# A change to a kernel

A Trainium2 kernel in raw Bass. Each change is traced through the code before it is run; then its result is given, and at the end why.

## The inputs

From the reference program:

~~~python
kernel_name = 'mk_conv_attn_hybrid_d2_conv_nhwc256_r2_813df9'
~~~

The reference program's inputs, by name, type and shape:

~~~text
x: float32 [2, 32, 32, 128]
L0_conv_qkv_w: float32 [128, 384]
L0_conv_qkv_b: float32 [384]
L0_conv_rpb: float32 [8, 13, 13]
L0_conv_proj_w: float32 [128, 128]
L0_conv_proj_b: float32 [128]
L0_conv_g1_w: float32 [128, 32]
L0_conv_g1_b: float32 [32]
L0_conv_g2_w: float32 [32, 1]
L0_conv_g2_b: float32 [1]
L0_conv_ln_g: float32 [128]
L0_conv_ln_b: float32 [128]
L1_attn_Wt: float32 [128, 32]
L1_attn_Wx: float32 [128, 32]
L1_attn_bh: float32 [32]
L1_attn_Wa: float32 [32, 1]
L1_attn_ba: float32 [1]
L1_ffn_gate_w: float32 [128, 8]
L1_ffn_gate_b: float32 [8]
L1_ffn_w1: float32 [8, 128, 512]
L1_ffn_b1: float32 [8, 512]
L1_ffn_w2: float32 [8, 512, 128]
L1_ffn_b2: float32 [8, 128]
~~~

## The kernel

This version passes the check below. Parts that the changes do not touch are left out, as marked.

~~~python
from contextlib import ExitStack
import numpy as np
import concourse.bass as bass
from concourse import mybir
F32 = mybir.dt.float32
I32 = mybir.dt.int32
U32 = mybir.dt.uint32
ALU = mybir.AluOpType
ACT = mybir.ActivationFunctionType
AX = mybir.AxisListType.X
P = 128
B, HT, WD, C = 2, 32, 32, 128
NT = B * HT * WD
L = HT * WD
ROWS = P // WD
NB = NT // P
BPI = NB // B
KW_ = 7
HALO = KW_ // 2
NH, HD = 8, 16
HP = 32
NG = 4
TOP, INNER, BOTTOM = range(3)
KEY_ROWS = (ROWS + 4, ROWS + 2 * HALO, ROWS + 4)
KEYS = tuple(rows * WD for rows in KEY_ROWS)
KMAX = KEYS[INNER]
CHUNKS = tuple(-(-k // P) for k in KEYS)
PW = CHUNKS[INNER] * P
VB = 12
NR = 2 * NB
U = 32
GH = C // 4
QPG = P // U
CH = 8
NE, FF = 8, 512
FC = FF // P
CAP = -(-5 * NT // (4 * NE))
TILES = NE * CAP // P
HALF = CAP - 2 * P
REC = 272
NOWHERE = 1e6
T = NB * CH
BIG = 1e30
FLT_MAX = float(np.finfo(np.float32).max)
SCALE = float(HD) ** -0.5
_COLS = [("wqe", C), ("wqo", C), ("wk", C), ("wv", C), ("g1w", GH), ("bqe", 1), ("bqo", 1), ("bk", 1),
# ... lines 47 to 54 left out
CST_COLS = _n
CST_FIRST = CST["bg1"][0]
def kind_of(j):
    return TOP if j % BPI == 0 else BOTTOM if j % BPI == BPI - 1 else INNER
def first_key(j):
    img, at = divmod(j, BPI)
    return img * L + (0, (ROWS * at - HALO) * WD, L - KEYS[BOTTOM])[kind_of(j)]
def value_block(j, c):
    img, at = divmod(j, BPI)
# ... lines 64 to 67 left out
def chunks_before(rho):
    return sum(CHUNKS[kind_of(p // 2)] for p in range(rho))
def tiles_of(e):
    k = e // 2 * 5
    return range(k, k + 2) if e % 2 == 0 else range(k + 2, k + 5)
def parts_of(e):
    k = e // 2 * 5
    if e % 2 == 0:
        return ((k, 0, 0, P), (k + 1, 0, P, P), (k + 2, 0, 2 * P, HALF))
    return ((k + 2, HALF, 0, HALF), (k + 3, 0, HALF, P), (k + 4, 0, HALF + P, P))
class Chain:
    def __init__(self, eng, sem):
        self.eng, self.sem, self.n = eng, sem, 0
    def __call__(self, instruction):
        self.n += 1
        instruction.then_inc(self.sem, 1)
        self.eng.wait_ge(self.sem, self.n)
    def end(self):
        self.eng.sem_clear(self.sem)
        self.n = 0
# ... lines 88 to 101 left out
def program(nc, cst_d, xT_d, x_d, top_d, inner_d, bottom_d, w1_d, w2_d, b2_d, xbuf_d, out_d):
    with ExitStack() as ctx:
        def sb(name, shape, dt=F32):
            return ctx.enter_context(nc.sbuf_tensor(name, shape, dt))
        def sem(name):
            return ctx.enter_context(nc.semaphore(name))
        cst = sb("cst", [P, CST_COLS])
        def c_(name, lo=0, hi=None):
            a, b = CST[name]
            return cst[:, a + lo:(a + hi if hi is not None else b)]
# ... lines 112 to 119 left out
        arena = sb("arena", [P, 23552])
        q_par = [qT, arena[:, 0:NT]]
        o = NT
        vals = arena[:, o:o + B * VB * NH * HP].rearrange("p (n h d) -> p n h d", n=B * VB, h=NH)
        o += B * VB * NH * HP
        btab = []
        for k in KEYS:
            btab.append(arena[:, o:o + NH * k].rearrange("p (h k) -> p h k", h=NH))
            o += NH * k
        nlog = [arena[:, o + i * NG * KMAX:o + (i + 1) * NG * KMAX].rearrange("p (g k) -> p g k", g=NG)
                for i in range(2)]
        o += 2 * NG * KMAX
        prob = [arena[:, o + i * NG * PW:o + (i + 1) * NG * PW].rearrange("p (g k) -> p g k", g=NG)
                for i in range(2)]
        o += 2 * NG * PW
        pts = [arena[:, o + i * NG * PW:o + (i + 1) * NG * PW].rearrange("p (c k) -> p c k", c=PW // P)
               for i in range(2)]
        w1 = arena[:, 0:NE * FF].rearrange("p (e f) -> p e f", e=NE)
        w2 = arena[:, NE * FF:2 * NE * FF].rearrange("p (e c d) -> p e c d", e=NE, c=FC)
        o = 2 * NE * FF
        ring = [arena[:, o + i * QPG * L:o + (i + 1) * QPG * L].rearrange("p (c j) -> p c j", c=QPG)
                for i in range(3)]
        b2w = arena[:, o + 3 * QPG * L:o + 3 * QPG * L + TILES * C].rearrange("p (n c) -> p n c", n=TILES)
        xe = arena[:, o:o + TILES * REC].rearrange("p (n c) -> p n c", n=TILES)
        o += TILES * REC
        xeT = arena[:, o:o + NE * CAP]
        o += NE * CAP
        h = [arena[:, o + i * FC * CAP:o + (i + 1) * FC * CAP].rearrange("p (c k) -> p c k", c=FC) for i in range(2)]
        o += 2 * FC * CAP
        assert o <= 2 * NE * FF + 3 * QPG * L
        ots = [sb(f"ots{i}", [P, 2 * P]) for i in range(2)]
        otn = [sb(f"otn{i}", [P, 2 * P]) for i in range(2)]
        mn = [sb(f"mn{i}", [P, NG]) for i in range(2)]
        rz = sb("rz", [P, NH])
# ... lines 154 to 158 left out
        gt = sb("gt", [P, NB])
        k4 = sb("k4", [P, NT])
        q4 = sb("q4", [P, B * L // QPG])
        pm = sb("pm", [P, L])
# ... lines 163 to 183 left out
        lge = sb("lge", [P, TILES, NE])
        zg = sb("zg", [P, TILES])
        prb = sb("prb", [P, TILES])
        dest = sb("dest", [P, TILES], U32)
        ye = sb("ye", [P, TILES, C])
        high = sb("high", [P, 3, C])
        low = sb("low", [P, 3, C])
        fill = sb("fill", [P, 3, C])
        good = sb("good", [P, 3, C], U32)
        ps = ctx.enter_context(nc.psum_tensor("ps", [P, 8 * 512], F32))
        def bank(i, lo=0, hi=512):
            return ps[:, 512 * i + lo:512 * i + hi]
        ld_cst, ld_rest, ld_x, ld_w = sem("ld_cst"), sem("ld_rest"), sem("ld_x"), sem("ld_w")
# ... lines 197 to 208 left out
        kp_done = sem("kp_done")
        pool_sums, dve_sums, h_ready, h_used = sem("pool_sums"), sem("dve_sums"), sem("h_ready"), sem("h_used")
        least_ready, pm_ready = sem("least_ready"), sem("pm_ready")
        mt_done, mt_ready, pvm_done = sem("mt_done"), sem("mt_ready"), sem("pvm_done")
        t2_ready, xn_ready, xnT_done, xnT_ready = sem("t2_ready"), sem("xn_ready"), sem("xnT_done"), sem("xnT_ready")
        lg_done, oh_ready, cum_done, slot_ready = sem("lg_done"), sem("oh_ready"), sem("cum_done"), sem("slot_ready")
        blank_ready, blank_st, ld_b2 = sem("blank_ready"), sem("blank_st"), sem("ld_b2")
        t2_st = [sem(f"t2_st{i}") for i in range(2)]
        scattered = [sem(f"scattered{i}") for i in range(2)]
        ld_xe = [sem(f"ld_xe{i}") for i in range(NE // 2)]
        xeT_done, xeT_ready = sem("xeT_done"), sem("xeT_ready")
        w1_done, ha_ready, hd_ready = sem("w1_done"), sem("ha_ready"), sem("hd_ready")
        w2_done, ye_ready, y_out = sem("w2_done"), sem("ye_ready"), sem("y_out")
        ge_ready, prb_ready, b2w_ready, dest_ready = sem("ge_ready"), sem("prb_ready"), sem("b2w_ready"), sem("dest_ready")
        out_st = sem("out_st")
        dve_chain = sem("dve_chain")
        def act_turned(rho, c):
            return chunks_before(rho) - rho + (1 if c == 0 else 2)
        def turn_bank(rho, c):
            return 4 + (chunks_before(rho) + c) % 2
        def slot_bank(k):
            k %= 5
            return bank(6, k * P, (k + 1) * P) if k < 2 else bank(7, (k - 2) * P, (k - 1) * P)
        block = ctx.enter_context(nc.Block())
        @block.sync
        def _(sp):
            sp.dma_start(cst[:, 0:CST_FIRST], cst_d[:, 0:CST_FIRST]).then_inc(ld_cst, 16)
            for i in range(2):
                sp.dma_start(xT[:, i * 512:(i + 1) * 512], xT_d[:, i * 512:(i + 1) * 512]).then_inc(ld_xT[i], 16)
            sp.dma_start(btab[TOP].rearrange("p h k -> p (h k)"), top_d).then_inc(ld_tab[TOP], 16)
            for i in range(2, 4):
                sp.dma_start(xT[:, i * 512:(i + 1) * 512], xT_d[:, i * 512:(i + 1) * 512]).then_inc(ld_xT[i], 16)
            sp.dma_start(cst[:, CST_FIRST:CST_COLS], cst_d[:, CST_FIRST:CST_COLS]).then_inc(ld_rest, 16)
            sp.dma_start(btab[INNER].rearrange("p h k -> p (h k)"), inner_d).then_inc(ld_tab[INNER], 16)
            sp.dma_start(x_all[:, :, :], x_d.rearrange("(n p) c -> p n c", p=P)).then_inc(ld_x, 16)
            sp.dma_start(btab[BOTTOM].rearrange("p h k -> p (h k)"), bottom_d).then_inc(ld_tab[BOTTOM], 16)
            sp.wait_ge(blank_ready, 1)
            sp.dma_start(xbuf_d.rearrange("(n p) c -> p n c", p=P),
                         rec[0][:, None, :].broadcast_to([P, TILES, REC])).then_inc(blank_st, 16)
            sp.wait_ge(pv_done, NR)
            sp.dma_start(w1, w1_d.rearrange("p (e f) -> p e f", e=NE)).then_inc(ld_w, 16)
            sp.dma_start(w2, w2_d.rearrange("p (e c d) -> p e c d", e=NE, c=FC)).then_inc(ld_w, 16)
            sp.dma_start(b2w, b2_d.rearrange("p (n c) -> p n c", n=TILES)).then_inc(ld_b2, 16)
            for i in range(NB):
                sp.wait_ge(t2_ready, i + 1)
                sp.dma_start(out_d[i * P:(i + 1) * P, :], rec[i % 2][:, C:2 * C]).then_inc(t2_st[i % 2], 16)
            sp.wait_ge(h_used, T)
            for i in range(2):
                sp.wait_ge(scattered[i], 16 * NB // 2)
            for q in range(NE // 2):
                n = TILES // (NE // 2)
                src = xbuf_d[q * n * P:(q + 1) * n * P, :].rearrange("(n p) c -> p n c", p=P)
                sp.dma_start(xe[:, q * n:(q + 1) * n, :], src).then_inc(ld_xe[q], 16)
            sp.wait_ge(out_st, 16 * TILES)
            for i in range(2):
                sp.wait_ge(t2_st[i], 16 * NB // 2)
        @block.gpsimd
        def _(pool):
            nc.gpsimd.memset(vals[:, :, :, HD:HD + 1], 1.0)
            nc.gpsimd.memset(vals[:, :, :, HD + 1:HP], 0.0)
            for t in prob:
                last = nc.gpsimd.memset(t[:, :, KMAX:PW], 0.0)
            last.then_inc(pads_ready, 1)
            nc.gpsimd.memset(x_one[:, :, C:C + 1], 1.0)
            for t in rec:
                nc.gpsimd.memset(t[:, 0:2 * C + NE], 0.0)
                last = nc.gpsimd.memset(t[:, 2 * C + NE:REC], NOWHERE)
            last.then_inc(blank_ready, 1)
            def key_query_sums(t):
                i, s = divmod(t, CH)
                img = i // BPI
                if t == 0:
                    pool.wait_ge(n_ready, NG * NR)
                    pool.wait_ge(k4_ready, 2)
                    pool.wait_ge(q4_ready, 1)
                elif t == 1:
                    pool.wait_ge(p_ready, NG * NR)
                elif t == 2:
                    pool.wait_ge(pt_done, chunks_before(NR))
                else:
                    pool.wait_ge(h_used, t - 2)
                if t == BPI * CH:
                    pool.wait_ge(k4_ready, 4)
                    pool.wait_ge(q4_ready, 2)
                for c in range(3):
                    n = L if c < 2 else L // 2
                    m = i * U + c * CH + s
                    last = nc.gpsimd.tensor_scalar(ring[t % 3][:, c, 0:n], k4[:, img * L:img * L + n], q4[:, m:m + 1],
                                                   1.0, ALU.add, ALU.mult)
                last.then_inc(pool_sums, 1)
            def scatter(i):
                pool.wait_ge(slot_ready, i + 1)
                if i == 0:
                    pool.wait_ge(blank_st, 16)
                nc.gpsimd.indirect_dma_start(xbuf_d, bass.IndirectOffsetOnAxis(ap=slots[i % 2][:, :], axis=0),
                                             rec[i % 2][:, :], None, bounds_check=NE * CAP - 1,
                                             oob_is_err=False).then_inc(scattered[i % 2], 16)
            key_query_sums(0)
            key_query_sums(1)
            for t in range(T):
                i, s = divmod(t, CH)
                if s == 6 and i >= 2:
                    scatter(i - 2)
                if t + 2 < T:
                    key_query_sums(t + 2)
            scatter(NB - 2)
            scatter(NB - 1)
            n = TILES // (NE // 2)
            pool.wait_ge(ld_b2, 16)
            for q in range(NE // 2):
                pool.wait_ge(prb_ready, q + 1)
                for k in range(q * n, (q + 1) * n):
                    last = nc.gpsimd.tensor_scalar(b2w[:, k, :], b2w[:, k, :], prb[:, k:k + 1], 1.0, ALU.mult, ALU.mult)
                last.then_inc(b2w_ready, 1)
            pool.wait_ge(dest_ready, 1)
            for i in range(2):
                pool.wait_ge(t2_st[i], 16 * NB // 2)
            for e in range(NE):
                pool.wait_ge(y_out, e + 1)
                for k in tiles_of(e):
                    nc.gpsimd.indirect_dma_start(out_d, bass.IndirectOffsetOnAxis(ap=dest[:, k:k + 1], axis=0),
                                                 ye[:, k, :], None, bounds_check=NT - 1,
                                                 oob_is_err=False).then_inc(out_st, 16)
        @block.tensor
        def _(pe):
            pe.wait_ge(ld_cst, 16)
            def project_in(i, banks):
                pe.wait_ge(ld_xT[i], 16)
                for w, to, done in (("wqe", banks[0], q_done), ("wqo", banks[1], q_done), ("wk", banks[2], k_done)):
                    nc.tensor.matmul(bank(to), c_(w), xT[:, i * 512:(i + 1) * 512], start=True,
                                     stop=True).then_inc(done, 1)
            def value_rows(group, to):
                for n in range(4):
                    at = value_tokens(4 * group + n)
                    m = P // 2 if (4 * group + n) % VB == VB - 1 else P
                    last = nc.tensor.matmul(bank(to, n * C, (n + 1) * C)[0:m, :], xT[:, at:at + m], c_("wv"),
                                            start=True, stop=True)
                last.then_inc(v_done, 1)
            def gate_rows(to):
                for i in range(NB):
                    last = nc.tensor.matmul(bank(to, i * GH, (i + 1) * GH), xT[:, i * P:(i + 1) * P], c_("g1w"),
                                            start=True, stop=True)
                last.then_inc(g1_done, 1)
# ... lines 352 to 378 left out
            def values(rho):
                j, r = divmod(rho, 2)
                chunks = CHUNKS[kind_of(j)]
                pe.wait_ge(ptd_ready, rho + 1)
                pe.wait_ge(pta_ready, act_turned(rho, 0 if chunks == 2 else 2))
                if r == 0 and j:
                    pe.wait_ge(ots_ready, j)
# ... lines 386 to 458 left out
            def key_rows(img, banks):
                for i in range(2):
                    at = img * L + i * 512
                    pe.wait_ge(tT_ready, 2 * img + i + 1)
                    nc.tensor.matmul(bank(banks[i]), c_("wx4"), xT[:, at:at + 512],
                                     start=True, stop=True).then_inc(k4_done, 1)
            def query_columns(img, to):
                by4 = xT[:, img * L:(img + 1) * L].rearrange("p (m g) -> p g m", g=QPG)
                for g in range(QPG):
# ... lines 468 to 492 left out
            def turn_main(p):
                pe.wait_ge(pm_ready, p + 1)
                if p == 0:
                    pe.wait_ge(k4_ready, 4)
                for half in range(2):
                    if p:
                        pe.wait_ge(mt_ready, 2 * p - 1 + half)
                    for k in range(4):
                        last = nc.tensor.transpose(bank(4 + half, k * P, (k + 1) * P),
                                                   pm[:, (4 * half + k) * P:(4 * half + k + 1) * P], c_("ident"))
                    last.then_inc(mt_done, 1)
            def attend(p, half):
                pe.wait_ge(mt_ready, 2 * p + 1 + half)
                if half == 0 and p:
                    pe.wait_ge(t2_ready, p)
                for k in range(BPI // 2 * half, BPI // 2 * (half + 1)):
                    last = nc.tensor.matmul(bank(6, 0, C + 1), ptm[:, k, :], x_one[:, p // BPI * BPI + k, :],
                                            start=(k == 0), stop=(k == BPI - 1))
                if half:
                    last.then_inc(pvm_done, 1)
            def turn_normed(p):
                pe.wait_ge(xn_ready, p + 1)
                if p:
                    pe.wait_ge(xnT_ready, p)
                nc.tensor.transpose(bank(7, 0, P), rec[p % 2][:, 0:C], c_("ident")).then_inc(xnT_done, 1)
            def logits(p):
                pe.wait_ge(xnT_ready, p + 1)
                if p:
                    pe.wait_ge(oh_ready, p)
                nc.tensor.matmul(bank(7, P, P + NE), xnT[:, :], c_("gate"), start=True, stop=True).then_inc(lg_done, 1)
            def counts(p):
                pe.wait_ge(oh_ready, p + 1)
                if p:
                    pe.wait_ge(slot_ready, p)
                at = bank(7, P + NE, P + 2 * NE)
                nc.tensor.matmul(at, c_("tri"), oh[:, :], start=True, stop=False)
                nc.tensor.matmul(at, ones[:, :], osum[:, :], start=False, stop=True).then_inc(cum_done, 1)
            pe.wait_ge(ptd_ready, NR)
            pe.wait_ge(pta_ready, chunks_before(NR) - NR)
            pe.wait_ge(ots_ready, NB)
            pe.wait_ge(y_ready, NB)
            for t in range(T):
# ... lines 535 to 543 left out
                if t == BPI * CH - 2:
                    pe.wait_ge(dve_sums, BPI * CH)
                    for half in range(2):
                        last = nc.tensor.matmul(bank(2 + half), c_("wx4"), xT[:, L + half * 512:L + (half + 1) * 512],
                                                start=True, stop=True)
                    last.then_inc(kp_done, 1)
# ... lines 550 to 555 left out
                if p >= 1 and s == 4:
                    counts(p - 1)
                if p >= 0 and s in (4, 5):
                    attend(p, s - 4)
                energies(t)
            p = NB - 1
            turn_normed(p - 1)
            logits(p - 1)
            turn_main(p)
            counts(p - 1)
            attend(p, 0)
            attend(p, 1)
            turn_normed(p)
            logits(p)
            counts(p)
            def turn_slots(q):
                pe.wait_ge(ld_xe[q], 16)
                if q:
                    pe.wait_ge(xeT_ready, 2 * q)
                for k in range(5):
                    last = nc.tensor.transpose(bank(4 + k // 4, k % 4 * P, (k % 4 + 1) * P), xe[:, 5 * q + k, 0:C],
                                               c_("ident"))
                    if k >= 3:
                        last.then_inc(xeT_done, 1)
            def first_product(e):
                pe.wait_ge(xeT_ready, 2 * (e // 2) + 2)
                for c in range(FC):
                    if e and c < 2:
                        pe.wait_ge(ha_ready, 2 * e - 1 + c)
                    elif e:
                        pe.wait_ge(hd_ready, 2 * e - 3 + c)
                    nc.tensor.matmul(bank(c, 0, CAP), w1[:, e, c * P:(c + 1) * P], xeT[:, e * CAP:(e + 1) * CAP],
                                     start=True, stop=True).then_inc(w1_done, 1)
            def second_product(e):
                pe.wait_ge(ha_ready, 2 * e + 2)
                pe.wait_ge(hd_ready, 2 * e + 2)
                if e >= 2:
                    pe.wait_ge(ye_ready, e - 1)
                for k, row, at, n in parts_of(e):
                    to = slot_bank(k)
                    if e % 2 == 0 and e and n == HALF:
                        pe.wait_ge(ye_ready, e)
                    for c in range(FC):
                        last = nc.tensor.matmul(to[row:row + n, :], h[e % 2][:, c, at:at + n], w2[:, e, c, :],
                                                start=(c == 0), stop=(c == FC - 1))
                last.then_inc(w2_done, 1)
            pe.wait_ge(ld_w, 32)
            pe.wait_ge(oh_ready, NB)
            pe.wait_ge(slot_ready, NB)
            pe.wait_ge(mt_ready, 2 * NB)
            turn_slots(0)
            first_product(0)
            for e in range(NE):
                if e % 2 == 0 and e + 2 < NE:
                    turn_slots(e // 2 + 1)
# ... lines 611 to 614 left out
        def _(act):
            act.wait_ge(small_ready, 1)
            def query_rows(i, banks):
                for r in range(2):
                    act.wait_ge(q_done, 2 * i + r + 1)
                    nc.scalar.activation(q_par[r][:, i * 512:(i + 1) * 512], bank(banks[r]), ACT.Identity,
                                         bias=sbq[:, r:r + 1], scale=SCALE).then_inc(q_ready, 1)
            def soften(rho, gs):
                j, r = divmod(rho, 2)
                n = KEYS[kind_of(j)]
                for g in gs:
                    act.wait_ge(n_ready, NG * rho + g + 1)
                    if g == 0 and rho >= 2:
                        act.wait_ge(pt_done, chunks_before(rho - 1))
                    nc.scalar.activation(prob[r][:, g, 0:n], nlog[r][:, g, 0:n], ACT.Exp, bias=mn[r][:, g:g + 1],
                                         scale=-1.0).then_inc(p_ready, 1)
            def turned(rho, c):
                act.wait_ge(pt_done, chunks_before(rho) + c + 1)
                if c == 0 and rho >= 2:
                    act.wait_ge(pv_done, rho - 1)
                nc.scalar.activation(pts[rho % 2][:, c, :], bank(turn_bank(rho, c)), ACT.Copy).then_inc(pta_ready, 1)
            def heads_out(j):
                act.wait_ge(pv_done, 2 * j + 2)
                if j >= 2:
                    act.wait_ge(otn_ready, j - 1)
                nc.scalar.activation(ots[j % 2][:, :], bank(6, 0, 2 * P), ACT.Copy).then_inc(ots_ready, 1)
            query_rows(0, (0, 1))
            query_rows(1, (3, 4))
            act.wait_ge(pads_ready, 1)
            soften(0, range(NG))
            query_rows(2, (4, 5))
            query_rows(3, (7, 4))
            for rho in range(NR):
                if rho >= 2 and rho % 2 == 0:
                    heads_out((rho - 2) // 2)
                if rho == 1:
                    act.wait_ge(gz_ready, 1)
                    nc.scalar.activation(gt[:, :], gz[:, :], ACT.Tanh, bias=hg2b[:, :], scale=0.5).then_inc(gt_ready, 1)
                if rho + 1 < NR:
                    soften(rho + 1, (0, 1))
# ... lines 655 to 659 left out
            for i in range(2):
                act.wait_ge(tT_done, i + 1)
                nc.scalar.activation(xT[:, i * 512:(i + 1) * 512], bank(i), ACT.Copy).then_inc(tT_ready, 1)
            for i in range(2):
                act.wait_ge(k4_done, i + 1)
                nc.scalar.activation(k4[:, i * 512:(i + 1) * 512], bank(2 + i), ACT.Copy).then_inc(k4_ready, 1)
            def hidden_units(t):
                act.wait_ge(pool_sums, t + 1)
                act.wait_ge(dve_sums, t + 1)
                nc.scalar.activation(ring[t % 3], ring[t % 3], ACT.Tanh).then_inc(h_ready, 1)
            def soften_main(p):
                act.wait_ge(least_ready, p + 1)
                nc.scalar.activation(pm[:, :], pm[:, :], ACT.Exp, bias=nmin[:, :], scale=-1.0).then_inc(pm_ready, 1)
            for t in range(T):
                hidden_units(t)
                i, s = divmod(t, CH)
                if s == 1 and i:
                    soften_main(i - 1)
            soften_main(NB - 1)
            def turned_slots(q):
                n = TILES // (NE // 2)
                act.wait_ge(xeT_done, 2 * q + 1)
                nc.scalar.activation(xeT[:, q * n * P:(q * n + 4) * P], bank(4), ACT.Copy).then_inc(xeT_ready, 1)
                act.wait_ge(xeT_done, 2 * q + 2)
                nc.scalar.activation(xeT[:, (q * n + 4) * P:(q + 1) * n * P], bank(5, 0, P), ACT.Copy).then_inc(xeT_ready, 1)
            def weights(q):
                n = TILES // (NE // 2)
                nc.scalar.activation(lge[:, q * n:(q + 1) * n, :], xe[:, q * n:(q + 1) * n, 2 * C:2 * C + NE],
                                     ACT.Exp).then_inc(ge_ready, 1)
            def rectified(e):
                if e >= 2:
                    act.wait_ge(w2_done, e - 1)
                for c in range(2):
                    act.wait_ge(w1_done, FC * e + c + 1)
                    nc.scalar.activation(h[e % 2][:, c, :], bank(c, 0, CAP), ACT.Relu,
                                         bias=c_("b1", e * FC + c, e * FC + c + 1)).then_inc(ha_ready, 1)
            turned_slots(0)
            weights(0)
            rectified(0)
            for e in range(NE):
                if e % 2 == 0 and e + 2 < NE:
                    turned_slots(e // 2 + 1)
                    weights(e // 2 + 1)
                if e + 1 < NE:
                    rectified(e + 1)
        @block.vector
        def _(dve):
            link = Chain(dve, dve_chain)
            dve.wait_ge(ld_cst, 16)
            nc.vector.tensor_scalar(sbq[:, :], cst[:, CST["bqe"][0]:CST["bqo"][1]], SCALE, None,
                                    ALU.mult).then_inc(small_ready, 1)
            def key_rows(i, frm):
                dve.wait_ge(k_done, i + 1)
                nc.vector.tensor_scalar(kT[:, i * 512:(i + 1) * 512], bank(frm), c_("bk"), None,
                                        ALU.add).then_inc(k_ready, 1)
            def value_rows(group, frm):
                dve.wait_ge(v_done, group + 1)
                nc.vector.tensor_tensor(vals[:, 4 * group:4 * (group + 1), :, 0:HD],
                                        bank(frm).rearrange("p (n h d) -> p n h d", n=4, h=NH),
                                        c_("bv").rearrange("p (h d) -> p h d", h=NH)[:, None, :, :].broadcast_to(
                                            [P, 4, NH, HD]), ALU.add).then_inc(v_ready, 1)
            def gate_sums(frm):
# ... lines 722 to 747 left out
            def inverse(j):
# ... lines 749 to 752 left out
                nc.vector.tensor_copy(rzx[j % 2][:, :].rearrange("p (h d) -> p h d", h=NH),
                                      rz[:, :, None].broadcast_to([P, NH, HP])).then_inc(rz_ready, 1)
                link.end()
            def scaled(j):
# ... lines 757 to 769 left out
            PARTS = 16
# ... lines 771 to 853 left out
            dve.wait_ge(q4_done, 1)
            nc.vector.tensor_scalar(q4[:, 0:L // QPG], bank(0, 0, L // QPG), c_("bh"), None, ALU.add).then_inc(q4_ready, 1)
            scaled(NB - 1)
            gated(NB - 1)
            def key_query_sums(t):
                i, s = divmod(t, CH)
                if t == 0:
                    dve.wait_ge(k4_ready, 2)
                    dve.wait_ge(q4_ready, 1)
                elif t == 1:
                    dve.wait_ge(p_ready, NG * NR)
                elif t == 2:
                    dve.wait_ge(pt_done, chunks_before(NR))
                else:
                    dve.wait_ge(h_used, t - 2)
                if t == BPI * CH:
                    dve.wait_ge(kp_done, 1)
                    dve.wait_ge(q4_ready, 2)
                keys = ps[:, 2 * 512:4 * 512]
                for c in range(2, QPG):
                    lo = L // 2 if c == 2 else 0
                    m = i * U + c * CH + s
                    last = nc.vector.tensor_scalar(ring[t % 3][:, c, lo:L], keys[:, lo:L], q4[:, m:m + 1], None, ALU.add)
                last.then_inc(dve_sums, 1)
            def least(p):
                dve.wait_ge(h_used, CH * (p + 1))
                if p:
                    dve.wait_ge(mt_done, 2 * p)
                nc.vector.tensor_tensor_reduce(out=pm[:, :], in0=ps[:, 0:L], in1=c_("ba").broadcast_to([P, L]),
                                               scale=-1.0, scalar=3e38, op0=ALU.add, op1=ALU.min,
                                               accum_out=nmin[:, :]).then_inc(least_ready, 1)
            def turned_main(p):
                for half in range(2):
                    dve.wait_ge(mt_done, 2 * p + half + 1)
                    if p and half == 0:
                        dve.wait_ge(pvm_done, p)
                    nc.vector.tensor_copy(ptm[:, 4 * half:4 * half + 4, :].rearrange("p k q -> p (k q)"),
                                          bank(4 + half)).then_inc(mt_ready, 1)
            def attended(p):
                r = rec[p % 2]
                dve.wait_ge(pvm_done, p + 1)
                if p >= 2:
                    dve.wait_ge(scattered[p % 2], 16 * (p // 2))
                    dve.wait_ge(t2_st[p % 2], 16 * (p // 2))
                else:
                    dve.wait_ge(blank_st, 16)
                link(nc.vector.reciprocal(rzm[:, :], bank(6, C, C + 1)))
                link(nc.vector.scalar_tensor_tensor(r[:, C:2 * C], bank(6, 0, C), rzm[:, :], y_all[:, p, :], ALU.mult, ALU.add))
                dve.sem_inc(t2_ready, 1)
                link(nc.vector.bn_stats(stats[:, :], r[:, C:2 * C]))
                link(nc.vector.bn_aggr(mv[:, :], stats[:, :]))
                link(nc.vector.tensor_scalar(sv[:, 0:1], mv[:, 1:2], 1e-5, 0.5, ALU.add, ALU.mult))
                link.end()
            def normed(p):
                r = rec[p % 2]
                rsqrt_one(nc, link, sy[:, 0:1], sv[:, 0:1], sw[:, 0:1])
                nc.vector.tensor_copy(r[:, 2 * C + NE:2 * C + NE + 1], c_("ids", p, p + 1))
                link(nc.vector.tensor_scalar(r[:, 0:C], r[:, C:2 * C], mv[:, 0:1], sy[:, 0:1], ALU.subtract, ALU.mult))
                link.end()
                dve.sem_inc(xn_ready, 1)
            def turned_normed(p):
                dve.wait_ge(xnT_done, p + 1)
                if p:
                    dve.wait_ge(lg_done, p)
                nc.vector.tensor_copy(xnT[:, :], bank(7, 0, P)).then_inc(xnT_ready, 1)
            def route(p):
                dve.wait_ge(lg_done, p + 1)
                if p:
                    dve.wait_ge(cum_done, p)
                link(nc.vector.tensor_tensor_reduce(out=lg[:, :], in0=bank(7, P, P + NE), in1=c_("gateb"), scale=1.0,
                                                    scalar=-3e38, op0=ALU.add, op1=ALU.max, accum_out=mx[:, :]))
                link(nc.vector.scalar_tensor_tensor(oha[:, :], lg[:, :], mx[:, :], c_("first"), ALU.is_equal, ALU.mult))
                link(nc.vector.tensor_reduce(ohw[:, :], oha[:, :], AX, ALU.max))
                link(nc.vector.tensor_scalar(oh[:, :], oha[:, :], ohw[:, :], None, ALU.is_equal))
                dve.sem_inc(oh_ready, 1)
                nc.vector.tensor_scalar(rec[p % 2][:, 2 * C:2 * C + NE], lg[:, :], mx[:, :], None, ALU.subtract)
                link.end()
            def slotted(p):
                cum = bank(7, P + NE, P + 2 * NE)
                dve.wait_ge(cum_done, p + 1)
                if p >= 2:
                    dve.wait_ge(scattered[p % 2], 16 * (p // 2))
                link(nc.vector.tensor_tensor(over[:, :], cum, c_("limit"), ALU.is_gt))
                link(nc.vector.scalar_tensor_tensor(over[:, :], over[:, :], NOWHERE, cum, ALU.mult, ALU.add))
                link(nc.vector.tensor_tensor_reduce(out=over[:, :], in0=over[:, :], in1=oh[:, :], scale=1.0, scalar=0.0,
                                                    op0=ALU.mult, op1=ALU.add, accum_out=slot[:, :]))
                link(nc.vector.tensor_tensor(osum[:, :], osum[:, :], oh[:, :], ALU.add))
                link(nc.vector.tensor_scalar(slots[p % 2][:, :], slot[:, :], -1.0, None, ALU.add))
                link.end()
                dve.sem_inc(slot_ready, 1)
# ... lines 944 to 946 left out
            for t in range(T):
# ... lines 948 to 966 left out
                if p >= 0 and s == 3:
                    turned_main(p)
                if p >= 1 and s == 5:
                    slotted(p - 1)
# ... lines 971 to 973 left out
                    normed(p)
                if p >= 0 and s == 0:
                    least(p)
                if t + 2 < T:
                    key_query_sums(t + 2)
            p = NB - 1
            least(p)
            turned_normed(p - 1)
            route(p - 1)
            slotted(p - 1)
            turned_main(p)
            attended(p)
            normed(p)
            turned_normed(p)
            route(p)
            slotted(p)
            def weights(q):
                n = TILES // (NE // 2)
                lo, hi = q * n, (q + 1) * n
                if q == 0:
                    for i in range(NE // 2):
                        dve.wait_ge(ld_xe[i], 16)
                    nc.vector.tensor_copy(dest[:, :], xe[:, :, 2 * C + NE]).then_inc(dest_ready, 1)
                dve.wait_ge(ge_ready, q + 1)
                link(nc.vector.tensor_reduce(zg[:, lo:hi], lge[:, lo:hi, :], AX, ALU.add))
                link(nc.vector.reciprocal(prb[:, lo:hi], zg[:, lo:hi]))
                link.end()
                dve.sem_inc(prb_ready, 1)
            def rectified(e):
                if e >= 2:
                    dve.wait_ge(w2_done, e - 1)
                for c in range(2, FC):
                    dve.wait_ge(w1_done, FC * e + c + 1)
                    nc.vector.tensor_scalar(h[e % 2][:, c, :], bank(c, 0, CAP), c_("b1", e * FC + c, e * FC + c + 1), 0.0,
                                            ALU.add, ALU.max).then_inc(hd_ready, 1)
            def slots_out(e):
                dve.wait_ge(w2_done, e + 1)
                dve.wait_ge(b2w_ready, e // 2 + 1)
                tiles = tiles_of(e)
                n = len(tiles)
                y = ye[:, tiles[0]:tiles[0] + n, :]
                for k in tiles:
                    link(nc.vector.scalar_tensor_tensor(ye[:, k, :], slot_bank(k), prb[:, k:k + 1], b2w[:, k, :],
                                                        ALU.mult, ALU.add))
                dve.sem_inc(ye_ready, 1)
                link(nc.vector.tensor_scalar(high[:, 0:n, :], y, FLT_MAX, 1e4, ALU.is_gt, ALU.mult))
                link(nc.vector.tensor_scalar(low[:, 0:n, :], y, -FLT_MAX, -1e4, ALU.is_lt, ALU.mult))
                link(nc.vector.tensor_scalar(good[:, 0:n, :], y, 0.0, 0.0, ALU.mult, ALU.is_equal))
                link(nc.vector.tensor_tensor(fill[:, 0:n, :], high[:, 0:n, :], low[:, 0:n, :], ALU.add))
                link(nc.vector.copy_predicated(fill[:, 0:n, :], good[:, 0:n, :], y))
                link(nc.vector.tensor_tensor(y, fill[:, 0:n, :], xe[:, tiles[0]:tiles[0] + n, C:2 * C], ALU.add))
                link.end()
                dve.sem_inc(y_out, 1)
            weights(0)
            rectified(0)
            for e in range(NE):
                if e % 2 == 0 and e + 2 < NE:
                    weights(e // 2 + 1)
                if e + 1 < NE:
                    rectified(e + 1)
                slots_out(e)
def _layouts(i):
    f = np.float32
    a = {k: np.asarray(v) for k, v in i.items()}
    rows = lambda v: np.broadcast_to(v.reshape(1, -1), (P, v.size))
    col = lambda v: v.reshape(-1, 1)
    qkv, qb = a["L0_conv_qkv_w"], a["L0_conv_qkv_b"]
    heads = lambda v, par: np.where(np.arange(C).reshape(1, C) // HD % 2 == par, v, f(0))
    proj = np.zeros((NG, HP, 2, C), f)
    proj[:, :HD] = a["L0_conv_proj_w"].reshape(NG, 2, HD, C).transpose(0, 2, 1, 3)
    proj[0, HD, 0] = a["L0_conv_proj_b"]
    sel = np.zeros((NG, HP, NG), f)
    sel[np.arange(NG), HD, np.arange(NG)] = 1.0
    wa = np.zeros((QPG, U, 2 * U), f)
    for g in range(QPG):
        wa[g, :, U - QPG + g] = a["L1_attn_Wa"][:, 0]
    b1 = a["L1_ffn_b1"].reshape(NE, FC, P).transpose(2, 0, 1)
    b2 = np.broadcast_to(a["L1_ffn_b2"][:, None, :], (NE, CAP, C)).reshape(TILES, P, C).transpose(1, 0, 2)
    parts = {
        "wqe": heads(qkv[:, :C], 0), "wqo": heads(qkv[:, :C], 1), "wk": qkv[:, C:2 * C], "wv": qkv[:, 2 * C:],
        "g1w": a["L0_conv_g1_w"], "bqe": col(heads(qb[None, :C], 0)), "bqo": col(heads(qb[None, :C], 1)),
        "bk": col(qb[C:2 * C]), "bv": rows(qb[2 * C:]), "ident": np.eye(P, dtype=f), "bg1": rows(a["L0_conv_g1_b"]),
        "g2w": rows(a["L0_conv_g2_w"]), "g2b": rows(a["L0_conv_g2_b"]), "proj": proj.reshape(P, 2 * C),
        "sel": sel.reshape(P, NG), "lng": rows(a["L0_conv_ln_g"]),
        "lnb": rows(a["L0_conv_ln_b"]), "wt": a["L1_attn_Wt"], "wx4": np.tile(a["L1_attn_Wx"], (1, QPG)),
        "wa": wa.reshape(P, 2 * U), "gate": a["L1_ffn_gate_w"], "gateb": rows(a["L1_ffn_gate_b"]),
        "b1": b1.reshape(P, NE * FC),
        "bh": col(np.tile(a["L1_attn_bh"], QPG)), "ba": rows(a["L1_attn_ba"]),
        "tri": np.triu(np.ones((P, P), f)), "first": rows(np.arange(NE, 0, -1).astype(f)),
        "limit": rows((np.arange(1, NE + 1) * CAP + 0.5).astype(f)),
        "ids": (np.arange(NB)[None, :] * P + np.arange(P)[:, None]).astype(f),
    }
    cst = np.concatenate([np.ascontiguousarray(parts[n], dtype=f) for n, _ in _COLS], axis=1)
    rpb = a["L0_conv_rpb"]
    tables = []
    for j in (0, 1, BPI - 1):
        kind, r0 = kind_of(j), ROWS * j
        k0 = first_key(j) // WD
        table = np.full((ROWS, WD, NH, KEY_ROWS[kind], WD), -BIG, f)
        for r in range(ROWS):
            top = min(max(r0 + r - HALO, 0), HT - KW_)
            up = top - (r0 + r) + KW_ - 1
            for w in range(WD):
                left = min(max(w - HALO, 0), WD - KW_)
                by = left - w + KW_ - 1
                table[r, w, :, top - k0:top - k0 + KW_, left:left + KW_] = rpb[:, up:up + KW_, by:by + KW_]
        tables.append(table.reshape(P, NH * KEYS[kind]))
    x = a["x"].reshape(NT, C)
    return {
        "cst": cst, "xT": np.ascontiguousarray(x.T), "x": np.ascontiguousarray(x),
        "top": tables[TOP], "inner": tables[INNER], "bottom": tables[BOTTOM],
        "w1": np.ascontiguousarray(a["L1_ffn_w1"].transpose(1, 0, 2)).reshape(C, NE * FF),
        "w2": np.ascontiguousarray(a["L1_ffn_w2"].reshape(NE, FC, P, C).transpose(2, 0, 1, 3)).reshape(P, NE * FC * C),
        "b2": np.ascontiguousarray(b2).reshape(P, TILES * C),
    }
def kernel(**inputs):
# ... lines 1090 to 1093 left out
    args = [nc.dram_tensor(n, v.shape, mybir.dt.from_np(v.dtype), kind="ExternalInput").ap() for n, v in arrays.items()]
    out = nc.dram_tensor("out", (NT, C), F32, kind="ExternalOutput").ap()
    xbuf = nc.dram_tensor("xbuf", (NE * CAP, REC), F32, kind="Internal").ap()
# ... lines 1097 to 1100 left out
~~~

## The check

Each version is built for the chip and then run in the instruction-level simulator with its race detector on. The run must end, and the outputs must be finite and agree with the reference within bounds. A version can fail by a data race, a semaphore race, a deadlock, NaN or inf, wrong values, a read of memory that it has not written, or a refusal by the build. The simulator fills memory that was never written with NaN and refuses most reads of bytes that still belong to an earlier tile. The race detector takes semaphore waits and drains, with what follows from them, as order. Queue order serves between TensorE's matmuls and transposes, except in the row-tile case below; on another engine it does not order a compute instruction's write after an earlier compute instruction's read, whatever the distance. It also counts as data races, when nothing orders them, two engines on one PSUM bank and 32-partition quadrant, reads included; two matmuls from different row tiles of one tiling mode into one bank and quadrant; and two Pool instructions in which different Q7 cores both read or both write the same 16 partitions, the cores being counted from each operand's start partition. A wait on an engine's compute instruction covers its earlier compute instructions. Most reads of SBUF or PSUM bytes last written under another tensor's name are refused, padding included.

## Change 1, to the kernel above

~~~diff
--- before.py
+++ after.py
@@ -140,8 +140,10 @@
         ring = [arena[:, o + i * QPG * L:o + (i + 1) * QPG * L].rearrange("p (c j) -> p c j", c=QPG)
                 for i in range(3)]
         b2w = arena[:, o + 3 * QPG * L:o + 3 * QPG * L + TILES * C].rearrange("p (n c) -> p n c", n=TILES)
-        xe = arena[:, o:o + TILES * REC].rearrange("p (n c) -> p n c", n=TILES)
-        o += TILES * REC
+        xe = arena[:, o:o + TILES * C].rearrange("p (n c) -> p n c", n=TILES)
+        o += TILES * C
+        xr = arena[:, o:o + TILES * (REC - C)].rearrange("p (n c) -> p n c", n=TILES)
+        o += TILES * (REC - C)
         xeT = arena[:, o:o + NE * CAP]
         o += NE * CAP
         h = [arena[:, o + i * FC * CAP:o + (i + 1) * FC * CAP].rearrange("p (c k) -> p c k", c=FC) for i in range(2)]
@@ -215,9 +217,9 @@
         blank_ready, blank_st, ld_b2 = sem("blank_ready"), sem("blank_st"), sem("ld_b2")
         t2_st = [sem(f"t2_st{i}") for i in range(2)]
         scattered = [sem(f"scattered{i}") for i in range(2)]
-        ld_xe = [sem(f"ld_xe{i}") for i in range(NE // 2)]
+        ld_xe, ld_xr = [sem(f"ld_xe{i}") for i in range(3)], sem("ld_xr")
         xeT_done, xeT_ready = sem("xeT_done"), sem("xeT_ready")
-        w1_done, ha_ready, hd_ready = sem("w1_done"), sem("ha_ready"), sem("hd_ready")
+        w1_done, h_out = sem("w1_done"), sem("h_out")
         w2_done, ye_ready, y_out = sem("w2_done"), sem("ye_ready"), sem("y_out")
         ge_ready, prb_ready, b2w_ready, dest_ready = sem("ge_ready"), sem("prb_ready"), sem("b2w_ready"), sem("dest_ready")
         out_st = sem("out_st")
@@ -255,10 +257,13 @@
             sp.wait_ge(h_used, T)
             for i in range(2):
                 sp.wait_ge(scattered[i], 16 * NB // 2)
-            for q in range(NE // 2):
-                n = TILES // (NE // 2)
-                src = xbuf_d[q * n * P:(q + 1) * n * P, :].rearrange("(n p) c -> p n c", p=P)
-                sp.dma_start(xe[:, q * n:(q + 1) * n, :], src).then_inc(ld_xe[q], 16)
+            def fetch(to, lo, hi, c0, c1, done):
+                src = xbuf_d[lo * P:hi * P, c0:c1].rearrange("(n p) c -> p n c", p=P)
+                sp.dma_start(to[:, lo:hi, :], src).then_inc(done, 16)
+            fetch(xe, 0, 3, 0, C, ld_xe[0])
+            fetch(xe, 3, 5, 0, C, ld_xe[1])
+            fetch(xr, 0, TILES, C, REC, ld_xr)
+            fetch(xe, 5, TILES, 0, C, ld_xe[2])
             sp.wait_ge(out_st, 16 * TILES)
             for i in range(2):
                 sp.wait_ge(t2_st[i], 16 * NB // 2)
@@ -313,22 +318,26 @@
                     key_query_sums(t + 2)
             scatter(NB - 2)
             scatter(NB - 1)
-            n = TILES // (NE // 2)
-            pool.wait_ge(ld_b2, 16)
-            for q in range(NE // 2):
-                pool.wait_ge(prb_ready, q + 1)
-                for k in range(q * n, (q + 1) * n):
+            def weighted_bias(q):
+                pool.wait_ge(prb_ready, 1)
+                for k in range(5 * q, 5 * q + 5):
                     last = nc.gpsimd.tensor_scalar(b2w[:, k, :], b2w[:, k, :], prb[:, k:k + 1], 1.0, ALU.mult, ALU.mult)
                 last.then_inc(b2w_ready, 1)
+            def send(k):
+                pool.wait_ge(y_out, k + 1)
+                nc.gpsimd.indirect_dma_start(out_d, bass.IndirectOffsetOnAxis(ap=dest[:, k:k + 1], axis=0),
+                                             ye[:, k, :], None, bounds_check=NT - 1,
+                                             oob_is_err=False).then_inc(out_st, 16)
+            pool.wait_ge(ld_b2, 16)
+            weighted_bias(0)
+            weighted_bias(1)
             pool.wait_ge(dest_ready, 1)
             for i in range(2):
                 pool.wait_ge(t2_st[i], 16 * NB // 2)
-            for e in range(NE):
-                pool.wait_ge(y_out, e + 1)
-                for k in tiles_of(e):
-                    nc.gpsimd.indirect_dma_start(out_d, bass.IndirectOffsetOnAxis(ap=dest[:, k:k + 1], axis=0),
-                                                 ye[:, k, :], None, bounds_check=NT - 1,
-                                                 oob_is_err=False).then_inc(out_st, 16)
+            for k in range(TILES):
+                if k in (2, 7):
+                    weighted_bias(2 + k // 5)
+                send(k)
         @block.tensor
         def _(pe):
             pe.wait_ge(ld_cst, 16)
@@ -562,43 +571,41 @@
             turn_normed(p - 1)
             logits(p - 1)
             turn_main(p)
+            attend(p, 0)
             counts(p - 1)
-            attend(p, 0)
             attend(p, 1)
             turn_normed(p)
             logits(p)
             counts(p)
             def turn_slots(q):
-                pe.wait_ge(ld_xe[q], 16)
                 if q:
+                    pe.wait_ge(ld_xe[2], 16)
                     pe.wait_ge(xeT_ready, 2 * q)
                 for k in range(5):
-                    last = nc.tensor.transpose(bank(4 + k // 4, k % 4 * P, (k % 4 + 1) * P), xe[:, 5 * q + k, 0:C],
+                    if q == 0 and k in (0, 3):
+                        pe.wait_ge(ld_xe[k // 3], 16)
+                    last = nc.tensor.transpose(bank(4 + k // 3, k % 3 * P, (k % 3 + 1) * P), xe[:, 5 * q + k, :],
                                                c_("ident"))
-                    if k >= 3:
+                    if k in (2, 4):
                         last.then_inc(xeT_done, 1)
             def first_product(e):
-                pe.wait_ge(xeT_ready, 2 * (e // 2) + 2)
+                pe.wait_ge(xeT_ready, e + 1)
                 for c in range(FC):
-                    if e and c < 2:
-                        pe.wait_ge(ha_ready, 2 * e - 1 + c)
-                    elif e:
-                        pe.wait_ge(hd_ready, 2 * e - 3 + c)
+                    if e:
+                        pe.wait_ge(h_out, FC * (e - 1) + c + 1)
                     nc.tensor.matmul(bank(c, 0, CAP), w1[:, e, c * P:(c + 1) * P], xeT[:, e * CAP:(e + 1) * CAP],
                                      start=True, stop=True).then_inc(w1_done, 1)
             def second_product(e):
-                pe.wait_ge(ha_ready, 2 * e + 2)
-                pe.wait_ge(hd_ready, 2 * e + 2)
-                if e >= 2:
-                    pe.wait_ge(ye_ready, e - 1)
+                pe.wait_ge(h_out, FC * (e + 1))
                 for k, row, at, n in parts_of(e):
                     to = slot_bank(k)
-                    if e % 2 == 0 and e and n == HALF:
-                        pe.wait_ge(ye_ready, e)
+                    if k >= 5:
+                        pe.wait_ge(ye_ready, k // 5 * 5 - 3 if k % 5 < 2 else k // 5 * 5)
                     for c in range(FC):
                         last = nc.tensor.matmul(to[row:row + n, :], h[e % 2][:, c, at:at + n], w2[:, e, c, :],
                                                 start=(c == 0), stop=(c == FC - 1))
-                last.then_inc(w2_done, 1)
+                    if row + n == P:
+                        last.then_inc(w2_done, 1)
             pe.wait_ge(ld_w, 32)
             pe.wait_ge(oh_ready, NB)
             pe.wait_ge(slot_ready, NB)
@@ -677,29 +684,24 @@
                     soften_main(i - 1)
             soften_main(NB - 1)
             def turned_slots(q):
-                n = TILES // (NE // 2)
-                act.wait_ge(xeT_done, 2 * q + 1)
-                nc.scalar.activation(xeT[:, q * n * P:(q * n + 4) * P], bank(4), ACT.Copy).then_inc(xeT_ready, 1)
-                act.wait_ge(xeT_done, 2 * q + 2)
-                nc.scalar.activation(xeT[:, (q * n + 4) * P:(q + 1) * n * P], bank(5, 0, P), ACT.Copy).then_inc(xeT_ready, 1)
-            def weights(q):
-                n = TILES // (NE // 2)
-                nc.scalar.activation(lge[:, q * n:(q + 1) * n, :], xe[:, q * n:(q + 1) * n, 2 * C:2 * C + NE],
-                                     ACT.Exp).then_inc(ge_ready, 1)
+                for i in range(2):
+                    act.wait_ge(xeT_done, 2 * q + i + 1)
+                    n, at = (3 - i) * P, (5 * q + 3 * i) * P
+                    nc.scalar.activation(xeT[:, at:at + n], bank(4 + i, 0, n), ACT.Copy).then_inc(xeT_ready, 1)
             def rectified(e):
                 if e >= 2:
-                    act.wait_ge(w2_done, e - 1)
-                for c in range(2):
+                    act.wait_ge(w2_done, (e - 2) // 2 * 5 + (2 if e % 2 == 0 else 5))
+                for c in range(FC):
                     act.wait_ge(w1_done, FC * e + c + 1)
                     nc.scalar.activation(h[e % 2][:, c, :], bank(c, 0, CAP), ACT.Relu,
-                                         bias=c_("b1", e * FC + c, e * FC + c + 1)).then_inc(ha_ready, 1)
+                                         bias=c_("b1", e * FC + c, e * FC + c + 1)).then_inc(h_out, 1)
             turned_slots(0)
-            weights(0)
             rectified(0)
+            act.wait_ge(ld_xr, 16)
+            nc.scalar.activation(lge[:, :, :], xr[:, :, C:C + NE], ACT.Exp).then_inc(ge_ready, 1)
             for e in range(NE):
                 if e % 2 == 0 and e + 2 < NE:
                     turned_slots(e // 2 + 1)
-                    weights(e // 2 + 1)
                 if e + 1 < NE:
                     rectified(e + 1)
         @block.vector
@@ -980,57 +982,42 @@
             least(p)
             turned_normed(p - 1)
             route(p - 1)
+            turned_main(p)
             slotted(p - 1)
-            turned_main(p)
             attended(p)
             normed(p)
             turned_normed(p)
             route(p)
             slotted(p)
-            def weights(q):
-                n = TILES // (NE // 2)
-                lo, hi = q * n, (q + 1) * n
-                if q == 0:
-                    for i in range(NE // 2):
-                        dve.wait_ge(ld_xe[i], 16)
-                    nc.vector.tensor_copy(dest[:, :], xe[:, :, 2 * C + NE]).then_inc(dest_ready, 1)
-                dve.wait_ge(ge_ready, q + 1)
-                link(nc.vector.tensor_reduce(zg[:, lo:hi], lge[:, lo:hi, :], AX, ALU.add))
-                link(nc.vector.reciprocal(prb[:, lo:hi], zg[:, lo:hi]))
-                link.end()
-                dve.sem_inc(prb_ready, 1)
-            def rectified(e):
-                if e >= 2:
-                    dve.wait_ge(w2_done, e - 1)
-                for c in range(2, FC):
-                    dve.wait_ge(w1_done, FC * e + c + 1)
-                    nc.vector.tensor_scalar(h[e % 2][:, c, :], bank(c, 0, CAP), c_("b1", e * FC + c, e * FC + c + 1), 0.0,
-                                            ALU.add, ALU.max).then_inc(hd_ready, 1)
+            dve.wait_ge(ld_xr, 16)
+            nc.vector.tensor_copy(dest[:, :], xr[:, :, C + NE]).then_inc(dest_ready, 1)
+            dve.wait_ge(ge_ready, 1)
+            link(nc.vector.tensor_reduce(zg[:, :], lge[:, :, :], AX, ALU.add))
+            nc.vector.reciprocal(prb[:, :], zg[:, :]).then_inc(prb_ready, 1)
+            link.end()
             def slots_out(e):
-                dve.wait_ge(w2_done, e + 1)
+                tiles = tiles_of(e)
                 dve.wait_ge(b2w_ready, e // 2 + 1)
-                tiles = tiles_of(e)
-                n = len(tiles)
-                y = ye[:, tiles[0]:tiles[0] + n, :]
-                for k in tiles:
-                    link(nc.vector.scalar_tensor_tensor(ye[:, k, :], slot_bank(k), prb[:, k:k + 1], b2w[:, k, :],
-                                                        ALU.mult, ALU.add))
-                dve.sem_inc(ye_ready, 1)
-                link(nc.vector.tensor_scalar(high[:, 0:n, :], y, FLT_MAX, 1e4, ALU.is_gt, ALU.mult))
-                link(nc.vector.tensor_scalar(low[:, 0:n, :], y, -FLT_MAX, -1e4, ALU.is_lt, ALU.mult))
-                link(nc.vector.tensor_scalar(good[:, 0:n, :], y, 0.0, 0.0, ALU.mult, ALU.is_equal))
-                link(nc.vector.tensor_tensor(fill[:, 0:n, :], high[:, 0:n, :], low[:, 0:n, :], ALU.add))
-                link(nc.vector.copy_predicated(fill[:, 0:n, :], good[:, 0:n, :], y))
-                link(nc.vector.tensor_tensor(y, fill[:, 0:n, :], xe[:, tiles[0]:tiles[0] + n, C:2 * C], ALU.add))
-                link.end()
-                dve.sem_inc(y_out, 1)
-            weights(0)
-            rectified(0)
+                if e == 0:
+                    dve.wait_ge(prb_ready, 1)
+                groups = [(k,) for k in tiles] if e == NE - 1 else [tiles]
+                for group in groups:
+                    for k in group:
+                        dve.wait_ge(w2_done, k + 1)
+                        nc.vector.scalar_tensor_tensor(ye[:, k, :], slot_bank(k), prb[:, k:k + 1], b2w[:, k, :],
+                                                       ALU.mult, ALU.add).then_inc(ye_ready, 1)
+                    n = len(group)
+                    y = ye[:, group[0]:group[0] + n, :]
+                    dve.wait_ge(ye_ready, group[-1] + 1)
+                    nc.vector.tensor_scalar(high[:, 0:n, :], y, FLT_MAX, 1e4, ALU.is_gt, ALU.mult)
+                    link(nc.vector.tensor_scalar(low[:, 0:n, :], y, -FLT_MAX, -1e4, ALU.is_lt, ALU.mult))
+                    nc.vector.tensor_scalar(good[:, 0:n, :], y, 0.0, 0.0, ALU.mult, ALU.is_equal)
+                    link(nc.vector.tensor_tensor(fill[:, 0:n, :], high[:, 0:n, :], low[:, 0:n, :], ALU.add))
+                    link(nc.vector.copy_predicated(fill[:, 0:n, :], good[:, 0:n, :], y))
+                    nc.vector.tensor_tensor(y, fill[:, 0:n, :], xr[:, group[0]:group[0] + n, 0:C],
+                                            ALU.add).then_inc(y_out, n)
+                    link.end()
             for e in range(NE):
-                if e % 2 == 0 and e + 2 < NE:
-                    weights(e // 2 + 1)
-                if e + 1 < NE:
-                    rectified(e + 1)
                 slots_out(e)
 def _layouts(i):
     f = np.float32
~~~

### Trace

1. The hunks in order.
- Arena: `xe` shrinks to TILES*C columns; a new `xr` holds the other REC-C columns.
- Semaphores: `ld_xe` has 3 entries, `ld_xr` is new, and `h_out` replaces `ha_ready`/`hd_ready`.
- SP: four `fetch` DMAs replace four record loads.
- Pool: `weighted_bias(q)` and a per-tile `send(k)`; waits on `prb_ready` 1, `y_out` k+1.
- PE: `attend(p, 0)` moves before `counts(p - 1)`; `turn_slots` splits 3+2 over banks 4 and 5; the waits of `first_product` and `second_product` change; `w2_done` counts per tile.
- ACT: `turned_slots` is reshaped, `rectified` covers all four chunks, and one Exp handles all tiles.
- DVE: `turned_main(p)` moves before `slotted(p - 1)`; `weights` is done once, `rectified` is removed, and `slots_out` waits per tile.

2. Sizes. NT=2048, CAP=320, TILES=20, HALF=64, QPG=4, L=1024. `xe` takes 2560 columns and `xr` 20*144=2880, together 5440 = 20*272, so `xeT` and `h` stay where they were. The end is 8192+5440+2560+2560=18752, below the asserted 20480. All lie in the one tensor `arena`, so no name changes.

3. Are the fetched columns the ones read? `xr` starts at record column 128. So `xr[.., 0:C]` is record C:2C, `xr[.., C:C+NE]` is the logits at 2C, and `xr[.., C+NE]` is the id at 2C+NE. ACT waits `ld_xr` 16 and DVE waits `ld_xr` 16 before reading. Tiles 0-2 wait `ld_xe[0]`, tiles 3-4 `ld_xe[1]`, and q>=1 waits `ld_xe[2]`, which covers 5..19. Each semaphore carries one DMA and is waited at its full 16. The fetches still follow `sp.wait_ge(h_used, T)` and both `scattered` waits. This data is ordered.

4. Transposes. Tiles 0,1,2 go to bank 4 columns 0:384, tiles 3,4 to bank 5 columns 0:256, with `xeT_done` at k=2 and k=4. ACT at i=0 copies 384 columns to 640q, at i=1 256 columns to 640q+384. Expert 2q needs columns 640q..640q+320, inside the first copy, and waits `xeT_ready` 2q+1; expert 2q+1 waits 2q+2. For q>=1 PE waits `xeT_ready` 2q, so both banks are read out. While PE writes bank 5, ACT reads bank 4 only. The first use of banks 4 and 5 follows the unchanged `pe.wait_ge(mt_ready, 2 * NB)`.

5. Hidden units. ACT increments `h_out` 4 times per expert. `first_product(e)` chunk c waits 4(e-1)+c+1, the read of that bank by `rectified(e-1)`. `second_product(e)` waits 4(e+1). Does `rectified(2)` overwrite `h[0]` too soon? It waits `w2_done` 2, which covers tiles 0 and 1 but not the lower half of tile 2, still part of expert 0. It also waits `w1_done` 9, from `first_product(2)`. The end of the PE loop is left out; if, as the ACT loop's order suggests, that product follows `second_product(0)`, the wait covers the half tile, since the Trainium skill states that matmuls complete in program order. The verdict does not lean on this.

6. The reordered tail, p=15. PE: `attend(15, 0)` waits `mt_ready` 31 and `t2_ready` 15. DVE: after `route(14)`, `turned_main(15)` waits `mt_done` 31 and 32, which `turn_main(15)` gives before `attend`. Then `counts(14)` waits `oh_ready` 15 and `slot_ready` 14, both earlier, and `slotted(14)` waits `cum_done` 15. `attended(15)` needs `pvm_done` 16, from `attend(15, 1)`. Every wait has an earlier producer, so no cycle forms.

7. Pool. `b2w_ready` reaches 2 before any send, enough for e=0..3. `weighted_bias(2)` follows `send(1)`, needing `y_out` 2 from e=0, and feeds e=4. `weighted_bias(3)` follows `send(6)`, needing `y_out` 7 from e=2, and feeds e=6. No deadlock. One oddity is `.then_inc(y_out, n)` with n of 2 or 3 on a compute instruction: the skill's overview says that compute semaphores step by 1. Whether the builder refuses another step is not shown, so this stays a residual risk.

8. `w2_done` per tile. For e=0 `parts_of` gives rows+n of 128, 128 and 64, so tiles 0 and 1 signal; for e=1 they are 128, 128, 128, so tiles 2, 3, 4 signal. The count after tile k is k+1, matching DVE's `dve.wait_ge(w2_done, k + 1)`. PE's reuse waits: k=5 waits `ye_ready` 2 (tiles 0, 1 read), k=7 waits 5 (tiles 2-4 read), k=15 waits 12 (through tile 11), k=19 waits 15. Reuse of a bank from the previous pair of experts is safe.

9. Is the bank safe within one expert? `slot_bank(0)` is bank 6 columns 0:128 and `slot_bank(1)` is bank 6 columns 128:256. PE finishes tile 0 and increments `w2_done` to 1, then issues tile 1's four matmuls into bank 6 on all 128 partitions; with k<5 there is no `ye_ready` wait at all. DVE passes `w2_done` 1 and reads bank 6 for tile 0 through `scalar_tensor_tensor(ye[:, k, :], slot_bank(k), ...)`. The removed `dve.wait_ge(w2_done, e + 1)` had held DVE until the whole expert was written.

10. Could another wait order the pair? Before tile 0 DVE waits `b2w_ready` 1 and `prb_ready` 1. Those come from Pool, DVE, and through them the exponentials on ACT; none follows tile 1's matmuls. ACT's Exp comes after `rectified(0)`, which depends on `first_product(0)` only. In the other direction, PE's tile 1 waits nothing that DVE's read of tile 0 raises. The pair is unordered, on one bank and all four quadrants. The Trainium skill's PSUM page says that columns being disjoint does not help: a different address in the same bank and quadrant still collides.

11. Middle and last trips. For e=3, `w2_done` 8 lets DVE read tile 7 in bank 7 while PE writes tile 8 in bank 7; tile 8's wait is `ye_ready` 5, already met. For e=7 the groups are single tiles, and tile 17 may be read in bank 7 while tile 18 is written there. So the exposure recurs for every expert.

12. DVE chain. `high` has no link, but the linked `low` behind it is waited, which covers it; `good` is covered by the linked `fill`. The last `tensor_tensor` reads `fill` unlinked; the next group's linked `low` precedes the next write of `fill`. `link.end()` clears after every chain increment was waited. `ye_ready` is waited before `y` is read. These close.

13. Weighing. Data placement, counts and progress hold. The fault met first is in `slots_out(0)`: DVE's read of tile 0 in bank 6 against PE's write of tile 1 in bank 6, with no wait between them. A detector that goes by semaphore order should report it whatever the timing. The `y_out` step of 2 or 3 is a lesser doubt. The forecast is a data race on a PSUM bank.

Verdict before the run: it fails with a data race (chance of passing: 7 in 100).

### Result

The version failed with a data race.

~~~text
PsumBankConflict: PSUM bank conflict (core 0): DVE READ(ps) and the earlier PE WRITE(ps) both use PSUM bank 6, partitions 0-31, and nothing orders them: the earlier instruction is PE instruction #2380 and engine DVE is only synchronized with PE instructions through #2376.
Prior Instruction I-3858 :  PE Matmult out=[dt.float32@ps_set+3200:[[4096, 128], [1, 128]]] in=[dt.float32@arena_set+4480:[[23552, 128], [1, 128]], dt.float32@arena_set+17280:[[23552, 128], [1, 128]]] start_tensor_calc=False stop_tensor_calc=True tile_size=(128, 128) tile_position=(0, 0)  update:S[w2_done]++1
Current Instruction I-7454 : DVE TensorScalarPtr wait:S[w2_done]>=1 out=[dt.float32@ye_set:[[2560, 128], [1, 128]]] in=[dt.float32@ps_set+3072:[[4096, 128], [1, 128]], dt.float32@prb_set:[[20, 128], [1, 1]], dt.float32@arena_set+20480:[[23552, 128], [1, 128]]] op0=AluOpType.mult reverse0=False op1=AluOpType.add reverse1=False apply_transpose=False is_tensor_scalar_addr=False is_scalar_tensor_tensor=True is_tensor_tensor_scan=False negate_second_output=False  update:S[ye_ready]++1
~~~

## Trying a fix

Step 9, and step 11 for later experts, found this. The DVE read at ps+3072 is tile 0, after w2_done>=1; PE #2380 at ps+3200 is tile 1, both in bank 6. DVE must wait for the expert's last complete tile, which also closes its bank.

~~~diff
--- before.py
+++ after.py
@@ -1004,5 +1004,5 @@
                 for group in groups:
                     for k in group:
-                        dve.wait_ge(w2_done, k + 1)
+                        dve.wait_ge(w2_done, tiles[-1] + 1)
                         nc.vector.scalar_tensor_tensor(ye[:, k, :], slot_bank(k), prb[:, k:k + 1], b2w[:, k, :],
                                                        ALU.mult, ALU.add).then_inc(ye_ready, 1)
~~~

Even experts now read bank 6 after both its tiles; odd experts read bank 7 after all three. The printed `ye_ready` waits guard both banks against the next pair. Even experts' target precedes their trailing half tile, so its reuse wait forms no cycle. The last expert keeps single-tile groups. Remaining risks are the left-out PE loop's order, on which reuse of `h` likely rests, and `y_out` steps of 2 or 3. Both look smaller than the cured fault. Chance of passing: 88 in 100.

The patched version passed the check.

The run confirms, for the build and the simulator, the one new wait and the progress of the whole program; it was not run on a chip. The patch cures the fault. Even experts may still be read while PE writes their trailing half tile. Given up is the overlap inside a bank: expert 7's tile 17 now waits for `w2_done` 20, so its single-tile groups split only the later work and the sends. The printed lines show no other place to mend.

## Why change 1 failed

The rule comes from the Trainium skill's PSUM page: two engines may not be in one bank and quadrant at once, disjoint columns included. On a chip an overlap raises `PSUM_COLLISION` and can corrupt the read. Before the change `w2_done` rose once per expert, after its last matmul, so `dve.wait_ge(w2_done, e + 1)` kept DVE out of the bank until the expert was written.

The trace in hindsight. Steps 9 and 10 decided it, and both hold. Step 11's exposure in expert 7, tile 17 read while tile 18 is written, is real by the code, and the patched version closes it with the same wait. Step 5 rested on the left-out end of the PE loop and said so. The passing run bears out, for build and simulator, that reuse of `h` is ordered, and it clears step 7's doubt over `.then_inc(y_out, n)` there.

To carry over. When a completion signal is refined from a whole group to each tile, check whether the next tile's matmuls write the PSUM bank and quadrants that the consumer is now released to read, even in other columns.
